# A change to a kernel

A Trainium2 kernel in raw Bass. Each change is traced through the code before it is run; then its result is given, and at the end why.

## The inputs

From the reference program:

~~~python
kernel_name = 'mk_recurrent_d1_jaxref_r4_6749d9'
~~~

The reference program's inputs, by name, type and shape:

~~~text
L0_attn_x: float32 [8, 512, 512]
L0_attn_Wq: float32 [512, 512]
L0_attn_bq: float32 [512]
L0_attn_Wk: float32 [512, 512]
L0_attn_bk: float32 [512]
L0_attn_Wv: float32 [512, 512]
L0_attn_bv: float32 [512]
L0_attn_Wo: float32 [512, 512]
L0_attn_bo: float32 [512]
L0_ffn_SU_ug: float32 [512]
L0_ffn_SU_dp: float32 [2048]
L0_ffn_Wscale_ug: float32 [4096]
L0_ffn_Wscale_dp: float32 [512]
L0_ffn_W_up: float32 [2048, 512]
L0_ffn_W_gate: float32 [2048, 512]
L0_ffn_W_down: float32 [512, 2048]
~~~

## The kernel

This version passes the check below. Parts that the changes do not touch are left out, as marked.

~~~python
from contextlib import ExitStack
import concourse.bass as bass
from concourse import mybir
F32 = mybir.dt.float32
F16 = mybir.dt.float16
BF16 = mybir.dt.bfloat16
I32 = mybir.dt.int32
ALU = mybir.AluOpType
ACT = mybir.ActivationFunctionType
AX_X = mybir.AxisListType.X
REDUCE_MAX = bass.bass_isa.ReduceOp.max
P = 128
CHUNKS, T, D = 8, 512, 512
F = 2048
HEAD_DIM = D // 16
KB = D // P
TB = T // P
NI = F // P
BLOCKS = F // 512
# ... lines 20 to 22 left out
TINY = 27
TINY_ROOT = 77
TINY_SQUARE = 2.0 ** -100
EXPONENT = 0x7F800000
BK, BV, BQ, SU_UG, SU_DP, WS_GATE, WS_UP = 0, 4, 8, 12, 16, 32, 48
VECS = 64
K, V, Q, O = range(4)
# ... lines 30 to 39 stand in the diff
    with ExitStack() as ctx:
        def sb(name, shape, dt=F32):
            return ctx.enter_context(nc.sbuf_tensor(name, shape, dt))
        def sem(name):
            return ctx.enter_context(nc.semaphore(name))
# ... lines 45 to 47 left out
        ug_raw = w_ug[:, :].rearrange("p (m b k n) -> p m b k n", m=2, b=BLOCKS, k=KB)
        ug = w_ug[:, :].bitcast(F16).rearrange("p (m b k s n) -> p m b k s n", m=2, b=BLOCKS, k=KB, s=2)
        down_raw = w_down[:, :].rearrange("p (k n) -> p k n", k=NI)
        down = w_down[:, :].bitcast(F16).rearrange("p (k s n) -> p k s n", k=NI, s=2)
        x_ln = sb("x_ln", [P, TB, D])
        x_res = sb("x_res", [P, TB, D])
        xt = sb("xt", [P, 2, KB, T], F16)
# ... lines 55 to 57 left out
        ctx_f = sb("ctx_f", [P, KB, T])
        ctx_s = sb("ctx_s", [P, 2, KB, T], F16)
        scratch = sb("scratch", [P, 4096])
# ... lines 61 to 70 stand in the diff
                    ctx_s[:, :, :, :].rearrange("p s k n -> p (s k n)").bitcast(F32)
                    .rearrange("p (k n) -> p k n", k=KB),
                    x_res[:, :, :], x_res[:, :, :]]
        vec = sb("vec", [P, VECS])
        row = sb("row", [P, 2, D])
        bo_row, ws_dp_row = row[:, 0, :], row[:, 1, :]
        ident = sb("ident", [P, P])
# ... lines 78 to 85 stand in the diff
        s_ug, i_ug = sb("s_ug", [P, 2]), sb("i_ug", [P, 2])
        coef_ug = sb("coef_ug", [P, 2, KB])
        bound = sb("bound", [P, NI])
# ... lines 89 to 91 left out
        coef_down = sb("coef_down", [P, NI])
        s_d, i_d = sb("s_d", [P, 1]), sb("i_d", [P, 1])
# ... lines 94 to 98 left out
        ctx_max, ctx_max_all = sb("ctx_max", [P, KB + 1]), sb("ctx_max_all", [P, 1])
        s_c, i_c, o_out = sb("s_c", [P, 1]), sb("i_c", [P, 1]), sb("o_out", [P, 1])
        ring = [ctx.enter_context(nc.psum_tensor(f"ring{i}", [P, 512], F32)) for i in range(4)]
# ... lines 102 to 107 stand in the diff
        dve_step = sem("dve_step")
        halves_set, ones_set = sem("halves_set"), sem("ones_set")
        attn_squared = sem("attn_squared")
        squared, normed = sem("squared"), sem("normed")
        norms_read, norms_ready = sem("norms_read"), sem("norms_ready")
        pool_passed, dve_passed = sem("pool_passed"), sem("dve_passed")
        max_ready, max_all_ready = sem("max_ready"), sem("max_all_ready")
        attn_bounded, pool_step = sem("attn_bounded"), sem("pool_step")
        attn_hi, attn_split = sem("attn_hi"), sem("attn_split")
        flown = sem("flown")
        hada_done, ffn_hi, ffn_split = sem("hada_done"), sem("ffn_hi"), sem("ffn_split")
        coef_ready = sem("coef_ready")
        var_ready, rstd_ready = sem("var_ready"), sem("rstd_ready")
        xn_ready, xp_done, xt_hi, xt_ready = sem("xn_ready"), sem("xp_done"), sem("xt_hi"), sem("xt_ready")
        qkv_done = sem("qkv_done")
        k_evicted, v_evicted, q_evicted = sem("k_evicted"), sem("v_evicted"), sem("q_evicted")
        v_used, ctx_made = sem("v_used"), sem("ctx_made")
        ctx_max_ready, ctx_max_all_ready, ctx_split = sem("ctx_max_ready"), sem("ctx_max_all_ready"), sem("ctx_split")
        gate_done, up_done = sem("gate_done"), sem("up_done")
        silu_ready, up_read, h_ready, down_step = sem("silu_ready"), sem("up_read"), sem("h_ready"), sem("down_step")
        z_ready, gate_ready = sem("z_ready"), sem("gate_ready")
        o_done, o_read, out_ready = sem("o_done"), sem("o_read"), sem("out_ready")
        def flat_attn(m):
# ... lines 131 to 137 stand in the diff
        def _(sp):
            def load_x_ln(c):
                sp.dma_start(x_ln[:, :, :], tokens(c)).then_inc(x_ln_loaded, 16)
            def load_x_res(c):
                sp.dma_start(x_res[:, :, :], tokens(c)).then_inc(x_res_loaded, 16)
            def store(c):
                for t in range(TB):
                    sp.wait_ge(out_ready, 4 * c + t + 1)
                    sp.dma_start(out[c, t * P:(t + 1) * P, :], x_res[:, t, :]).then_inc(out_stored, 16)
# ... lines 147 to 153 stand in the diff
            load_attn(V, wv_t)
            load_attn(Q, wq_t)
# ... lines 156 to 169 stand in the diff
            with sp.Fori(0, CHUNKS - 2) as c:
                sp.wait_ge(xp_done, 4 * c + 8)
                load_x_ln(c + 2)
# ... lines 173 to 178 left out
        def _(pool):
            pool.memset(minus_half[:, :], -0.5).then_inc(halves_set, 1)
            pool.memset(half[:, :], 0.5).then_inc(halves_set, 1)
            pool.wait_ge(halves_set, 2)
            def rstd_of(n):
                pool.wait_ge(var_ready, n + 1)
                pool.tensor_tensor(rstd[:, :], var_eps[:, :], minus_half[:, :], ALU.pow).then_inc(rstd_ready, 1)
            def ctx_max_of(c):
                pool.wait_ge(ctx_max_ready, c + 1)
                pool.sem_inc(pool_passed, 1)
                pool.partition_all_reduce(ctx_max_all[:, :], ctx_max[:, KB:KB + 1], P, REDUCE_MAX) \
                    .then_inc(ctx_max_all_ready, 1)
            def weight_max(n, a, b):
                pool.wait_ge(max_ready, n + 1)
                pool.partition_all_reduce(amax_all[:, a:b], amax[:, a:b], P, REDUCE_MAX) \
                    .then_inc(max_all_ready, 1)
            def attn_bound(m):
# ... lines 196 to 199 left out
                pool.tensor_tensor(amax_all[:, m:m + 1], amax_all[:, m:m + 1], half[:, 0:1], ALU.pow) \
                    .then_inc(attn_bounded, 1)
            rstd_of(0)
# ... lines 203 to 213 stand in the diff
                ctx_max_of(c)
                rstd_of(c + 1)
            ctx_max_of(CHUNKS - 1)
        @block.scalar
        def _(act):
            def split_attn(m):
                for k in range(KB):
                    act.activation(w_attn[:, m, HI, k, :], raw_attn[m][:, k, :], ACT.Copy,
                                   scale=s_attn[:, m:m + 1]).then_inc(attn_hi, 1)
            def xt_high(c):
                for k in range(KB):
                    act.wait_ge(xp_done, 4 * c + k + 1)
                    act.activation(xt[:, HI, k, :], ring[k][:, :], ACT.Copy).then_inc(xt_hi, 1)
            def square_attn(m):
                act.wait_ge(attn_raw_loaded[m], 16)
                if m:
                    act.wait_ge(attn_squared, m)
                act.activation(unkept if m != O else unkept_o, flat_attn(m), ACT.Square, accum_out=amax[:, m:m + 1]) \
# ... lines 232 to 251 stand in the diff
                                act.wait_ge(v_used, 4 * c + f)
                            act.activation(v_sb[:, :], bank[:, :], ACT.Identity,
                                           bias=vec[:, BV + f:BV + f + 1], scale=unscale).then_inc(v_evicted, 1)
                            continue
                        e, r, b, done = (e_k, r_k, BK, k_evicted) if m == K else (e_q, r_q, BQ, q_evicted)
                        if not (isinstance(c, int) and c == 0 and f == 0):
                            act.wait_ge(ctx_made, 4 * c + f)
# ... lines 259 to 285 stand in the diff
                    if first and i == 12:
                        act.wait_ge(coef_ready, 6)
                        split_attn(O)
            def silu_outs(c):
# ... lines 290 to 312 stand in the diff
            with act.Fori(1, CHUNKS - 1) as c:
                evict_qkv(c)
# ... lines 315 to 321 left out
        def _(dve):
            class Chain:
                def __init__(self, counter, base):
                    self.counter, self.base, self.n = counter, base, 0
                def after(self, ins):
                    self.n += 1
                    ins.then_inc(self.counter, 1)
                    dve.wait_ge(self.counter, self.base + self.n)
            prep = Chain(prep_step, 0)
            def pow2(chain, src, factor, scale, inverse, least=TINY):
                t = pw[:, 0:src.free_size()]
                chain.after(dve.tensor_scalar(t, src, factor, None, ALU.mult))
                chain.after(dve.tensor_scalar(t.bitcast(I32), t.bitcast(I32), EXPONENT, None, ALU.bitwise_and))
                chain.after(dve.tensor_scalar(inverse.bitcast(I32), t.bitcast(I32), float(least << 23),
                                              -float(TOP << 23), ALU.max, ALU.add))
                chain.after(dve.tensor_scalar(scale.bitcast(I32), inverse.bitcast(I32), -1.0,
                                              float(254 << 23), ALU.mult, ALU.add))
            def absmax(dst, src):
                return dve.tensor_reduce(dst, src, AX_X, ALU.max, apply_absolute_value=True)
# ... lines 341 to 348 stand in the diff
                for t in range(TB):
                    last = dve.bn_aggr(mean_var[:, t, :], stats[:, t, :])
                chain.after(last)
                dve.tensor_scalar(var_eps[:, :], mean_var[:, :, 1], EPS, None, ALU.add).then_inc(var_ready, 1)
# ... lines 353 to 355 left out
            def normalise(t):
                dve.tensor_scalar(x_ln[:, t, :], x_ln[:, t, :], mean_var[:, t, 0:1], rstd[:, t:t + 1],
                                  ALU.subtract, ALU.mult).then_inc(xn_ready, 1)
            def xt_low(c):
                for k in range(KB):
                    dve.wait_ge(xt_hi, 4 * c + k + 1)
                    dve.tensor_tensor(xt[:, LO, k, :], ring[k][:, :], xt[:, HI, k, :], ALU.subtract) \
                        .then_inc(xt_ready, 1)
            def attention(c, chain, between=()):
                for f in range(KB):
                    if 0 < f <= len(between):
                        between[f - 1]()
                    dve.wait_ge(k_evicted, 4 * c + f + 1)
                    chain.after(dve.scalar_tensor_tensor(e_k[:, :], e_k[:, :], 1.0, r_k[:, :], ALU.min, ALU.add))
                    dve.wait_ge(v_evicted, 4 * c + f + 1)
                    dve.tensor_tensor(e_k[:, :], e_k[:, :], v_sb[:, :], ALU.mult).then_inc(v_used, 1)
                    dve.wait_ge(v_used, 4 * c + f + 1)
                    dve.tensor_tensor_scan(r_k[:, :], e_k[:, :], e_k[:, :], 0.0, ALU.add, ALU.bypass)
                    dve.wait_ge(q_evicted, 4 * c + f + 1)
                    chain.after(dve.scalar_tensor_tensor(e_q[:, :], e_q[:, :], 1.0, r_q[:, :], ALU.min, ALU.add))
                    dve.tensor_tensor(ctx_f[:, f, :], e_q[:, :], r_k[:, :], ALU.mult).then_inc(ctx_made, 1)
                    dve.wait_ge(ctx_made, 4 * c + f + 1)
                    last = absmax(ctx_max[:, f:f + 1], ctx_f[:, f, :])
                chain.after(last)
                dve.tensor_reduce(ctx_max[:, KB:KB + 1], ctx_max[:, 0:KB], AX_X, ALU.max).then_inc(ctx_max_ready, 1)
# ... lines 381 to 388 left out
            def split_ctx(f, chain):
                chain.after(dve.tensor_scalar(ctx_s[:, HI, f, :], ctx_f[:, f, :], s_c[:, 0:1], None, ALU.mult))
                dve.scalar_tensor_tensor(ctx_s[:, LO, f, :], ctx_f[:, f, :], s_c[:, 0:1], ctx_s[:, HI, f, :],
                                         ALU.mult, ALU.subtract).then_inc(ctx_split, 1)
            def hidden(c, i, chain):
                dve.wait_ge(silu_ready, 16 * c + i + 1)
                dve.wait_ge(up_done, 16 * c + i + 1)
                if not (isinstance(c, int) and c == 0 and i == 0):
                    dve.wait_ge(h_ready, 16 * c + i)
# ... lines 398 to 407 stand in the diff
                dve.scalar_tensor_tensor(gate_g[:, t % 2, :], down_ps[t][:, :], i_d[:, 0:1], ws_dp_row,
                                         ALU.mult, ALU.mult).then_inc(z_ready, 1)
            def outputs(c, chain):
                gate_argument(c, 0)
                gate_argument(c, 1)
                for t in range(TB):
# ... lines 414 to 425 left out
                    dve.tensor_tensor(x_res[:, t, :], x_res[:, t, :], s_f, ALU.add).then_inc(out_ready, 1)
            def feed_forward(c, chain, last):
# ... lines 428 to 438 left out
                        normalise(i - 9)
                if not last:
# ... lines 441 to 454 stand in the diff
                    if i == 11:
                        prepare_o()
# ... lines 457 to 465 left out
            def weight_scale(m):
                dve.wait_ge(attn_bounded, m + 1)
                pow2(prep, amax_all[:, m:m + 1], MARGIN, s_attn[:, m:m + 1], i_attn[:, m:m + 1], TINY_ROOT)
                dve.tensor_scalar(i_attn[:, m:m + 1], i_attn[:, m:m + 1], 1.0 if m == O else 1.0 / X_SCALE,
                                  None, ALU.mult).then_inc(coef_ready, 1)
            def split_attn(m):
                for k in range(KB):
                    dve.wait_ge(attn_hi, 4 * m + k + 1)
                    dve.scalar_tensor_tensor(w_attn[:, m, LO, k, :], raw_attn[m][:, k, :], s_attn[:, m:m + 1],
                                             w_attn[:, m, HI, k, :], ALU.mult, ALU.subtract).then_inc(attn_split, 1)
# ... lines 476 to 486 left out
            def fly_columns(g):
                cols = down_raw[:, :, g * P:(g + 1) * P]
                prep.after(butterfly(cols, fly_cols, 4))
                prep.after(butterfly(fly_cols, cols, 8))
            def fly_four(raw, done):
                if done:
                    dve.wait_ge(flown, done)
                prep.after(butterfly(raw, fly_rows, 1))
                butterfly(fly_rows, raw, 2).then_inc(flown, 1)
# ... lines 496 to 547 stand in the diff
            prep.after(dve.tensor_scalar(bound[:, :], bound[:, :], su2[:, 0:1], float(D), ALU.mult, ALU.mult))
            prep.after(dve.tensor_tensor(bound[:, :], bound[:, :], norms[:, 0:NI], ALU.mult))
# ... lines 550 to 552 left out
            absmax(amax[:, M_COEF:M_COEF + 1], coef_down[:, :]).then_inc(max_ready, 1)
            dve.wait_ge(max_all_ready, 2)
# ... lines 555 to 557 left out
            for m, w in ((GATE, WS_GATE), (UP, WS_UP)):
                prep.after(dve.tensor_scalar(coef_ug[:, m, :], vec[:, SU_UG:SU_UG + KB], s_ug[:, m:m + 1],
                                             None, ALU.mult))
                dst = gate_out if m == GATE else up_out
                prep.after(dve.tensor_scalar(dst[:, :], vec[:, w:w + NI], i_ug[:, m:m + 1],
                                             D ** -0.5 / X_SCALE, ALU.mult, ALU.mult))
            dve.tensor_tensor(up_out[:, :], up_out[:, :], s_h[:, :], ALU.mult).then_inc(coef_ready, 1)
# ... lines 565 to 591 stand in the diff
            with dve.Fori(1, CHUNKS - 1) as c:
                chain = Chain(dve_step, c * steps - (steps - before))
# ... lines 594 to 600 left out
        def _(pe):
            def product(bank, pairs):
                for n, (lhs, rhs) in enumerate(pairs):
                    mm = pe.matmul(bank[:, :], lhs, rhs, start=(n == 0), stop=(n == len(pairs) - 1))
                return mm
            def transposes(c):
                pe.wait_ge(xn_ready, 4 * c + 4)
                for k in range(KB):
                    if not (isinstance(c, int) and c == 0):
                        if k % 2 == 0:
                            pe.wait_ge(silu_ready, 16 * c - 1 + k // 2)
                        else:
                            pe.wait_ge(up_read, 16 * c - 1 + k // 2)
                    for t in range(TB):
                        mm = pe.transpose(ring[k][:, t * P:(t + 1) * P], x_ln[:, t, k * P:(k + 1) * P], ident[:, :])
# ... lines 616 to 622 stand in the diff
                        mm = pe.matmul(down_ps[0][:, at + n:at + n + 1], squares[:, u % 2, k, n * P:(n + 1) * P],
                                       ones[:, :], start=(k == 0), stop=(k == KB - 1))
# ... lines 625 to 631 stand in the diff
                        if n < 4:
                            if not (isinstance(c, int) and c == 0):
                                pe.wait_ge(o_read, 4 * c - 4 + n + 1)
# ... lines 635 to 649 stand in the diff
            def gate_or_up(c, i, m):
# ... lines 651 to 665 stand in the diff
                else:
                    pe.wait_ge(silu_ready if m == GATE else up_read, 16 * c + i - 1)
                cols = slice(i % 4 * P, (i % 4 + 1) * P)
                pairs = []
                for k in range(KB):
                    w_hi, w_lo = ug[:, m, i // 4, k, HI, cols], ug[:, m, i // 4, k, LO, cols]
                    pairs += [(w_hi, xt[:, HI, k, :]), (w_hi, xt[:, LO, k, :]), (w_lo, xt[:, HI, k, :])]
                product(ring[(12 + n) % 4], pairs).then_inc(gate_done if m == GATE else up_done, 1)
# ... lines 674 to 687 stand in the diff
                mm.then_inc(down_step, 1)
            def out_product(c, last):
                pe.wait_ge(ctx_split, 4 * c + 4)
                if isinstance(c, int) and c == 0:
                    pe.wait_ge(attn_split, 16)
                for t in range(TB):
                    if not last:
                        pe.wait_ge(xt_ready, 4 * c + 4 + t + 1)
                    elif t % 2 == 0:
                        pe.wait_ge(silu_ready, 16 * c + 15 + t // 2)
                    else:
                        pe.wait_ge(up_read, 16 * c + 15 + t // 2)
                    cols = slice(t * P, (t + 1) * P)
                    pairs = []
                    for f in range(KB):
                        c_hi, c_lo = ctx_s[:, HI, f, cols], ctx_s[:, LO, f, cols]
# ... lines 704 to 730 stand in the diff
                    gate_or_up(c, i, UP)
                    if i >= 1:
                        down_product(c, i - 1)
                if not last:
                    transposes(c + 1)
# ... lines 736 to 755 stand in the diff
                transposes(1)
                down_product(0, NI - 1)
                out_product(0, False)
            pe.wait_ge(ident_loaded, 16)
            transposes(0)
# ... lines 761 to 767 stand in the diff
            with pe.Fori(1, CHUNKS - 1) as c:
                qkv(c)
# ... lines 770 to 772 left out
def kernel(**inputs):
# ... lines 774 to 776 left out
    def part(name):
        return np.asarray(inputs[name])
    def by_partition(v):
        return np.asarray(v).reshape(-1, P).T
    hadamard = np.ones((1, 1), np.float32)
    while hadamard.shape[0] < P:
        hadamard = np.block([[hadamard, hadamard], [hadamard, -hadamard]])
# ... lines 784 to 804 left out
~~~

## The check

Each version is built for the chip and then run in the instruction-level simulator with its race detector on. The run must end, and the outputs must be finite and agree with the reference within bounds. A version can fail by a data race, a semaphore race, a deadlock, NaN or inf, wrong values, a read of memory that it has not written, or a refusal by the build. The simulator fills memory that was never written with NaN and refuses most reads of bytes that still belong to an earlier tile. The race detector takes semaphore waits and drains, with what follows from them, as order. Queue order serves between TensorE's matmuls and transposes, except in the row-tile case below; on another engine it does not order a compute instruction's write after an earlier compute instruction's read, whatever the distance. It also counts as data races, when nothing orders them, two engines on one PSUM bank and 32-partition quadrant, reads included; two matmuls from different row tiles of one tiling mode into one bank and quadrant; and two Pool instructions in which different Q7 cores both read or both write the same 16 partitions, the cores being counted from each operand's start partition. A wait on an engine's compute instruction covers its earlier compute instructions. Most reads of SBUF or PSUM bytes last written under another tensor's name are refused, padding included.

## Change 1, to the kernel above

~~~diff
--- before.py
+++ after.py
@@ -30,10 +30,10 @@
 M_SU, M_GATE, M_UP, M_DOWN, M_COEF = range(4, 9)
 MAXIMA = 9
 GATE, UP = 0, 1
+UNITS = [(b, m) for b in range(BLOCKS) for m in (GATE, UP)]
 GROUPS = NI // KB
-UNITS = [(0, GATE), (0, UP)] + [(g, None) for g in range(GROUPS)] \
-    + [(b, m) for b in range(1, BLOCKS) for m in (GATE, UP)]
-ROOTS = 2 * NI + KB
+EARLY = 2
+AHEAD = EARLY * KB
 MARGIN = 1.02
 HI, LO = 0, 1
 def build(nc, x, wk_t, wv_t, wq_t, wo_t, gate_t, up_t, down_t, vecs, rows, ident_in, hada_in, out):
@@ -61,10 +61,12 @@
         silu = scratch[:, 0:1024].rearrange("p (r n) -> p r n", r=2)
         gate_g = scratch[:, 1024:2048].rearrange("p (r n) -> p r n", r=2)
         h_s = scratch[:, 2048:3072].bitcast(F16).rearrange("p (r s n) -> p r s n", r=2, s=2)
+        h_first = ctx_s[:, :, :, :].rearrange("p s k n -> p (s k n)").rearrange("p (r s n) -> p r s n", r=KB, s=2)
         h_f = scratch[:, 3072:3584]
         s_f = scratch[:, 3584:4096]
         squares = scratch[:, 0:2048].bitcast(BF16).rearrange("p (r k n) -> p r k n", r=2, k=KB)
         unkept = scratch[:, 2048:3072].bitcast(BF16)
+        unkept_down = scratch[:, 3072:4096].bitcast(BF16)
         unkept_o = ctx_s[:, 0, :, :].rearrange("p k n -> p (k n)").bitcast(BF16)
         fly = x_ln[:, :, :].rearrange("p t n -> p (t n)")
         raw_attn = [ctx_f[:, :, :],
@@ -78,8 +80,9 @@
         hada = sb("hada", [P, P])
         amax = sb("amax", [P, MAXIMA])
         amax_all = sb("amax_all", [P, MAXIMA])
-        norms = sb("norms", [P, ROOTS])
-        half = sb("half", [P, ROOTS])
+        norms = sb("norms", [P, 2 * NI])
+        down_sums = sb("down_sums", [P, GROUPS])
+        half = sb("half", [P, 2 * NI])
         ones = sb("ones", [P, 1], BF16)
         pw = sb("pw", [P, NI])
         s_attn, i_attn = sb("s_attn", [P, 4]), sb("i_attn", [P, 4])
@@ -102,6 +105,9 @@
         down_ps = [ctx.enter_context(nc.psum_tensor(f"down{i}", [P, 512], F32)) for i in range(TB)]
         ident_loaded, consts_loaded = sem("ident_loaded"), sem("consts_loaded")
         attn_raw_loaded = [sem(f"attn_raw_loaded{m}") for m in range(4)]
+        x_first_loaded = [sem(f"x_first_loaded{t}") for t in range(TB)]
+        down_loaded = [sem(f"down_loaded{g}") for g in range(GROUPS)]
+        down_squared, down_bounded = sem("down_squared"), sem("down_bounded")
         unit_loaded = [sem(f"unit_loaded{u}") for u in range(len(UNITS))]
         x_ln_loaded, x_res_loaded, out_stored = sem("x_ln_loaded"), sem("x_res_loaded"), sem("out_stored")
         prep_step = sem("prep_step")
@@ -131,7 +137,12 @@
             return raw_attn[m].rearrange("p k n -> p (k n)")
         block = ctx.enter_context(nc.Block())
         def part_at(b, m):
-            return (2 * b + m) * KB + (NI if b else 0)
+            return (2 * b + m) * KB + (NI if b >= EARLY else 0)
+        def early_bank(n):
+            return down_ps[1 + n % 3]
+        def h_slot(c, i):
+            return h_first[:, i] if isinstance(c, int) and c == 0 and i < KB else h_s[:, i % 2]
+        DOWN_AT = part_at(EARLY - 1, UP) + KB
         def tokens(i):
             return x[i, :, :].rearrange("(t p) d -> p t d", p=P)
         @block.sync
@@ -147,7 +158,8 @@
                 sp.wait_ge(out_stored, 64 * c + 64)
             def load_attn(m, w):
                 sp.dma_start(raw_attn[m], w.rearrange("(k p) n -> p k n", p=P)).then_inc(attn_raw_loaded[m], 16)
-            load_x_ln(0)
+            for t in range(TB):
+                sp.dma_start(x_ln[:, t, :], x[0, t * P:(t + 1) * P, :]).then_inc(x_first_loaded[t], 16)
             sp.dma_start(ident[:, :], ident_in).then_inc(ident_loaded, 16)
             load_attn(K, wk_t)
             sp.dma_start(vec[:, :], vecs).then_inc(consts_loaded, 16)
@@ -156,14 +168,16 @@
             sp.dma_start(hada[:, :], hada_in).then_inc(consts_loaded, 16)
             sp.dma_start(row[:, :, :], rows.partition_broadcast(P)).then_inc(consts_loaded, 16)
             for u, (b, m) in enumerate(UNITS):
-                if m is None:
-                    dst, src = down_raw[:, 4 * b:4 * b + 4, :], down_t[b * 512:(b + 1) * 512, :]
-                else:
-                    dst, src = ug_raw[:, m, b, :, :], (gate_t, up_t)[m][:, b * 512:(b + 1) * 512]
-                sp.dma_start(dst, src.rearrange("(k p) n -> p k n", p=P)).then_inc(unit_loaded[u], 16)
+                src = (gate_t, up_t)[m][:, b * 512:(b + 1) * 512]
+                sp.dma_start(ug_raw[:, m, b, :, :], src.rearrange("(k p) n -> p k n", p=P)) \
+                    .then_inc(unit_loaded[u], 16)
+            for g in range(GROUPS):
+                src = down_t[g * 512:(g + 1) * 512, :]
+                sp.dma_start(down_raw[:, KB * g:KB * g + KB, :], src.rearrange("(k p) n -> p k n", p=P)) \
+                    .then_inc(down_loaded[g], 16)
             sp.wait_ge(attn_split, 12)
             load_attn(O, wo_t)
-            sp.wait_ge(flown, len(UNITS))
+            sp.wait_ge(flown, len(UNITS) + GROUPS)
             load_x_ln(1)
             sp.wait_ge(attn_split, 16)
             load_x_res(0)
@@ -203,11 +217,15 @@
             for m in (K, V, Q):
                 attn_bound(m)
             weight_max(0, M_SU, M_SU + 1)
-            ctx_max_of(0)
             pool.wait_ge(norms_read, 1)
             pool.tensor_tensor(norms[:, :], norms[:, :], half[:, :], ALU.pow).then_inc(norms_ready, 1)
-            weight_max(1, M_GATE, M_DOWN + 1)
+            weight_max(1, M_GATE, M_UP + 1)
             weight_max(2, M_COEF, M_COEF + 1)
+            weight_max(3, M_DOWN, M_DOWN + 1)
+            pool.wait_ge(max_all_ready, 4)
+            pool.tensor_tensor(amax_all[:, M_DOWN:M_DOWN + 1], amax_all[:, M_DOWN:M_DOWN + 1], half[:, 0:1],
+                               ALU.pow).then_inc(down_bounded, 1)
+            ctx_max_of(0)
             attn_bound(O)
             rstd_of(1)
             with pool.Fori(1, CHUNKS - 1) as c:
@@ -232,20 +250,25 @@
                     .then_inc(attn_squared, 1)
             def square(u):
                 b, m = UNITS[u]
-                raw = down_raw[:, 4 * b:4 * b + 4, :] if m is None else ug_raw[:, m, b, :, :]
                 act.wait_ge(unit_loaded[u], 16)
                 if u >= 2:
                     act.wait_ge(normed, u - 1)
-                act.activation(squares[:, u % 2, :, :], raw, ACT.Square).then_inc(squared, 1)
+                act.activation(squares[:, u % 2, :, :], ug_raw[:, m, b, :, :], ACT.Square).then_inc(squared, 1)
+            def square_down(g):
+                act.wait_ge(down_loaded[g], 16)
+                if g:
+                    act.wait_ge(down_squared, g)
+                act.activation(unkept_down, down_raw[:, KB * g:KB * g + KB, :].rearrange("p k n -> p (k n)"),
+                               ACT.Square, accum_out=down_sums[:, g:g + 1]).then_inc(down_squared, 1)
             def evict_qkv(c, units=()):
                 units = list(units)
                 for f in range(KB):
                     for j, m in enumerate((K, V, Q)):
                         n = 3 * f + j
                         bank = ring[n % 4]
+                        if units:
+                            square(units.pop(0))
                         act.wait_ge(qkv_done, 12 * c + n + 1)
-                        if n and units:
-                            square(units.pop(0))
                         unscale = i_attn[:, m:m + 1]
                         if m == V:
                             if not (isinstance(c, int) and c == 0 and f == 0):
@@ -259,27 +282,32 @@
                         act.activation(e[:, :], bank[:, :], ACT.Exp, bias=vec[:, b + f:b + f + 1], scale=unscale)
                         act.activation(r[:, :], bank[:, :], ACT.Relu, bias=vec[:, b + f:b + f + 1],
                                        scale=unscale).then_inc(done, 1)
-                for u in units:
-                    square(u)
             def split_part(b, m):
                 for k in range(KB):
-                    act.wait_ge(hada_done, part_at(b, m) + k + 1)
-                    act.activation(ug[:, m, b, k, HI, :], ring[k][:, :], ACT.Copy,
+                    n = part_at(b, m) + k
+                    act.wait_ge(hada_done, n + 1)
+                    bank = early_bank(n) if b < EARLY else ring[k]
+                    act.activation(ug[:, m, b, k, HI, :], bank[:, :], ACT.Copy,
                                    scale=coef_ug[:, m, k:k + 1]).then_inc(ffn_hi, 1)
             def silu_gates(c):
                 first = isinstance(c, int) and c == 0
                 for i in range(NI):
-                    if first and i == 4:
+                    if first and i in (1, 2):
+                        split_part(1, i - 1)
+                    if first and i == 5:
                         act.wait_ge(coef_ready, 5)
-                        split_down()
-                        split_part(1, GATE)
-                        split_part(1, UP)
+                    if first and 5 <= i < 8:
+                        split_down(i - 5)
+                    if first and i == AHEAD:
+                        split_down(3)
+                        split_part(2, GATE)
+                        split_part(2, UP)
                     act.wait_ge(gate_done, 16 * c + i + 1)
                     if not (isinstance(c, int) and c == 0 and i < 2):
                         act.wait_ge(up_read, 16 * c + i - 1)
                     act.activation(silu[:, i % 2, :], ring[(12 + 2 * i) % 4][:, :], ACT.Silu,
                                    scale=gate_out[:, i:i + 1]).then_inc(silu_ready, 1)
-                    if first and i % 4 in (1, 2) and 1 <= i // 4 < BLOCKS - 1:
+                    if first and i > AHEAD and i % 4 in (1, 2) and i // 4 < BLOCKS - 1:
                         split_part(i // 4 + 1, i % 4 - 1)
                     if first and i == 8:
                         square_attn(O)
@@ -290,23 +318,25 @@
                 for t in range(TB):
                     act.wait_ge(z_ready, 4 * c + t + 1)
                     act.activation(gate_g[:, t % 2, :], gate_g[:, t % 2, :], ACT.Silu).then_inc(gate_ready, 1)
-            def split_down():
-                for k in range(NI):
-                    act.wait_ge(hada_done, 2 * KB + k + 1)
-                    act.activation(down[:, k, HI, :], down_ps[k % 4][:, :], ACT.Copy,
+            def split_down(g):
+                for k in range(KB * g, KB * g + KB):
+                    act.wait_ge(hada_done, DOWN_AT + k + 1)
+                    act.activation(down[:, k, HI, :], early_bank(DOWN_AT + k)[:, :], ACT.Copy,
                                    scale=coef_down[:, k:k + 1]).then_inc(ffn_hi, 1)
-            for m in (K, V, Q):
-                square_attn(m)
-                if m == K:
-                    xt_high(0)
+            square_attn(K)
+            xt_high(0)
             for m in (K, V, Q):
                 act.wait_ge(coef_ready, m + 1)
                 split_attn(m)
+                if m != Q:
+                    square_attn(m + 1)
             act.wait_ge(consts_loaded, 48)
             evict_qkv(0, range(len(UNITS)))
             act.wait_ge(coef_ready, 4)
             split_part(0, GATE)
             split_part(0, UP)
+            for g in range(GROUPS):
+                square_down(g)
             silu_gates(0)
             xt_high(1)
             silu_outs(0)
@@ -341,8 +371,11 @@
             def flat(ap):
                 return ap.rearrange("p k n -> p (k n)")
             def ln_stats(c, chain):
-                dve.wait_ge(x_ln_loaded, 16 * c + 16)
+                if not (isinstance(c, int) and c == 0):
+                    dve.wait_ge(x_ln_loaded, 16 * c)
                 for t in range(TB):
+                    if isinstance(c, int) and c == 0:
+                        dve.wait_ge(x_first_loaded[t], 16)
                     last = dve.bn_stats(stats[:, t, :], x_ln[:, t, :])
                 chain.after(last)
                 dve.sem_inc(dve_passed, 1)
@@ -398,10 +431,11 @@
                 dve.scalar_tensor_tensor(h_f, ring[(13 + 2 * i) % 4][:, :], up_out[:, i:i + 1], silu[:, i % 2, :],
                                          ALU.mult, ALU.mult).then_inc(up_read, 1)
                 dve.wait_ge(up_read, 16 * c + i + 1)
-                if not (isinstance(c, int) and c == 0 and i < 2):
+                h = h_slot(c, i)
+                if not (isinstance(c, int) and c == 0 and i < KB + 2):
                     dve.wait_ge(down_step, 16 * c + i - 1)
-                chain.after(dve.tensor_copy(h_s[:, i % 2, HI, :], h_f))
-                dve.tensor_tensor(h_s[:, i % 2, LO, :], h_f, h_s[:, i % 2, HI, :], ALU.subtract).then_inc(h_ready, 1)
+                chain.after(dve.tensor_copy(h[:, HI, :], h_f))
+                dve.tensor_tensor(h[:, LO, :], h_f, h[:, HI, :], ALU.subtract).then_inc(h_ready, 1)
             def gate_argument(c, t):
                 if t == 0:
                     dve.wait_ge(down_step, 16 * c + 16)
@@ -441,14 +475,14 @@
                     xt_low(c + 1)
                 outputs(c, chain)
             def first_feed_forward(chain):
-                for i in range(4, NI):
+                for i in range(AHEAD, NI):
                     hidden(0, i, chain)
                     if i % 4 == 0 and i // 4 < BLOCKS - 1:
                         fly_part(i // 4 + 1, GATE)
                         fly_part(i // 4 + 1, UP)
                     if i % 4 in (1, 2) and i // 4 < BLOCKS - 1:
                         split_part(i // 4 + 1, i % 4 - 1)
-                    if i == 7:
+                    if i == 10:
                         ctx_scale(0, chain)
                     if i == 10:
                         ln_stats(1, chain)
@@ -496,52 +530,50 @@
             def fly_part(b, m):
                 fly_four(ug_raw[:, m, b, :, :], part_at(b, m) // KB)
             def fly_down(g):
-                fly_four(down_raw[:, KB * g:KB * g + KB, :], 2 + g)
+                fly_four(down_raw[:, KB * g:KB * g + KB, :], 2 * EARLY + g)
             def split_down(g):
                 for k in range(KB * g, KB * g + KB):
-                    dve.wait_ge(ffn_hi, 2 * KB + k + 1)
-                    dve.scalar_tensor_tensor(down[:, k, LO, :], down_ps[k % 4][:, :], coef_down[:, k:k + 1],
+                    dve.wait_ge(ffn_hi, DOWN_AT + k + 1)
+                    dve.scalar_tensor_tensor(down[:, k, LO, :], early_bank(DOWN_AT + k)[:, :], coef_down[:, k:k + 1],
                                              down[:, k, HI, :], ALU.mult, ALU.subtract).then_inc(ffn_split, 1)
             def split_part(b, m):
                 for k in range(KB):
                     n = part_at(b, m) + k
                     dve.wait_ge(ffn_hi, n + 1)
-                    dve.scalar_tensor_tensor(ug[:, m, b, k, LO, :], ring[k][:, :], coef_ug[:, m, k:k + 1],
+                    bank = early_bank(n) if b < EARLY else ring[k]
+                    dve.scalar_tensor_tensor(ug[:, m, b, k, LO, :], bank[:, :], coef_ug[:, m, k:k + 1],
                                              ug[:, m, b, k, HI, :], ALU.mult, ALU.subtract).then_inc(ffn_split, 1)
             dve.memset(ones[:, :], 1.0).then_inc(ones_set, 1)
             ln_stats(0, prep)
             ln_scale(0, prep)
             for t in range(TB):
                 normalise(t)
+            weight_scale(K)
             xt_low(0)
-            for m in (K, V, Q):
+            split_attn(K)
+            for m in (V, Q):
                 weight_scale(m)
                 split_attn(m)
             dve.wait_ge(consts_loaded, 48)
             absmax(amax[:, M_SU:M_SU + 1], vec[:, SU_UG:SU_UG + KB]).then_inc(max_ready, 1)
             def columns(g):
-                for u in range(2, 2 + GROUPS):
-                    dve.wait_ge(unit_loaded[u], 16)
-                dve.wait_ge(squared, 2 + GROUPS)
+                if g == 0:
+                    dve.wait_ge(down_squared, GROUPS)
+                    dve.wait_ge(flown, 2 * EARLY)
                 fly_columns(g)
-            def part(m):
-                dve.wait_ge(unit_loaded[m], 16)
-                dve.wait_ge(squared, m + 1)
-                fly_part(0, m)
+            def part(b, m):
+                dve.wait_ge(squared, 2 * b + m + 1)
+                fly_part(b, m)
+            def read_norms():
+                dve.wait_ge(normed, len(UNITS))
+                dve.tensor_scalar(norms[:, :], down_ps[0][:, 0:2 * NI], MARGIN, TINY_SQUARE, ALU.mult, ALU.max) \
+                    .then_inc(norms_read, 1)
             chain = Chain(dve_step, 0)
-            attention(0, chain, (lambda: part(GATE), lambda: part(UP), lambda: columns(0)))
-            dve.wait_ge(normed, len(UNITS))
-            n_ps = down_ps[0]
-            prep.after(dve.tensor_copy(norms[:, 0:2 * NI], n_ps[:, 0:2 * NI]))
-            prep.after(dve.tensor_reduce(norms[:, 2 * NI:ROOTS],
-                                         n_ps[:, 2 * NI:2 * NI + 16].rearrange("p (g n) -> p n g", g=GROUPS),
-                                         AX_X, ALU.add))
-            dve.tensor_scalar(norms[:, :], norms[:, :], MARGIN, TINY_SQUARE, ALU.mult, ALU.max).then_inc(norms_read, 1)
-            columns(1)
+            attention(0, chain, (lambda: part(0, GATE), lambda: part(0, UP), lambda: part(1, GATE)))
+            read_norms()
             dve.wait_ge(norms_ready, 1)
-            prep.after(dve.tensor_reduce(amax[:, M_GATE:M_UP + 1], norms[:, 0:2 * NI].rearrange("p (m i) -> p m i", m=2),
-                                         AX_X, ALU.max))
-            dve.tensor_reduce(amax[:, M_DOWN:M_DOWN + 1], norms[:, 2 * NI:ROOTS], AX_X, ALU.max).then_inc(max_ready, 1)
+            dve.tensor_reduce(amax[:, M_GATE:M_UP + 1], norms[:, :].rearrange("p (m i) -> p m i", m=2),
+                              AX_X, ALU.max).then_inc(max_ready, 1)
             dve.wait_ge(max_all_ready, 1)
             prep.after(dve.tensor_tensor(su2[:, :], amax_all[:, M_SU:M_SU + 1], amax_all[:, M_SU:M_SU + 1], ALU.mult))
             prep.after(dve.tensor_tensor(bound[:, :], vec[:, WS_GATE:WS_GATE + NI], vec[:, WS_UP:WS_UP + NI], ALU.mult))
@@ -565,27 +597,43 @@
             dve.wait_ge(coef_ready, 4)
             split_part(0, GATE)
             split_part(0, UP)
+            part(1, UP)
+            columns(0)
+            prep.after(dve.tensor_reduce(amax[:, M_DOWN:M_DOWN + 1], down_sums[:, :], AX_X, ALU.add))
+            dve.tensor_scalar(amax[:, M_DOWN:M_DOWN + 1], amax[:, M_DOWN:M_DOWN + 1], MARGIN, TINY_SQUARE,
+                              ALU.mult, ALU.max).then_inc(max_ready, 1)
+            hidden(0, 0, chain)
+            split_part(1, GATE)
+            columns(1)
+            hidden(0, 1, chain)
+            split_part(1, UP)
             dve.wait_ge(max_all_ready, 3)
+            dve.wait_ge(down_bounded, 1)
             prep.after(dve.tensor_tensor(pw[:, 4:5], amax_all[:, M_COEF:M_COEF + 1],
                                          amax_all[:, M_DOWN:M_DOWN + 1], ALU.mult))
-            pow2(prep, pw[:, 4:5], F ** 0.5, s_d[:, :], i_d[:, :])
+            pow2(prep, pw[:, 4:5], (F * P) ** 0.5, s_d[:, :], i_d[:, :])
             prep.after(dve.tensor_scalar(coef_down[:, :], coef_down[:, :], s_d[:, 0:1], None, ALU.mult))
             dve.tensor_scalar(i_d[:, :], i_d[:, :], F ** -0.5, None, ALU.mult).then_inc(coef_ready, 1)
             columns(2)
-            hidden(0, 0, chain)
+            hidden(0, 2, chain)
             columns(3)
-            hidden(0, 1, chain)
-            for g in range(GROUPS):
-                fly_down(g)
-                if g:
-                    split_down(g - 1)
-            fly_part(1, GATE)
-            split_down(GROUPS - 1)
-            hidden(0, 2, chain)
             hidden(0, 3, chain)
-            split_part(1, GATE)
-            fly_part(1, UP)
-            split_part(1, UP)
+            fly_down(0)
+            hidden(0, 4, chain)
+            fly_down(1)
+            split_down(0)
+            fly_down(2)
+            hidden(0, 5, chain)
+            split_down(1)
+            fly_down(3)
+            split_down(2)
+            split_down(3)
+            fly_part(2, GATE)
+            hidden(0, 6, chain)
+            fly_part(2, UP)
+            hidden(0, 7, chain)
+            split_part(2, GATE)
+            split_part(2, UP)
             first_feed_forward(chain)
             before = chain.n
             steps = before + 1
@@ -616,7 +664,7 @@
                     mm.then_inc(xp_done, 1)
             def norm(u):
                 b, m = UNITS[u]
-                at = 2 * NI + 4 * b if m is None else m * NI + 4 * b
+                at = m * NI + 4 * b
                 pe.wait_ge(squared, u + 1)
                 for n in range(4):
                     for k in range(KB):
@@ -625,7 +673,8 @@
                 mm.then_inc(normed, 1)
             def qkv(c, units=()):
                 units = list(units)
-                pe.wait_ge(xt_ready, 4 * c + 4)
+                if not (isinstance(c, int) and c == 0):
+                    pe.wait_ge(xt_ready, 4 * c + 4)
                 for f in range(KB):
                     for j, m in enumerate((K, V, Q)):
                         n = 3 * f + j
@@ -635,15 +684,18 @@
                         else:
                             before = (n - 4) // 3
                             pe.wait_ge((k_evicted, v_evicted, q_evicted)[(n - 4) % 3], 4 * c + before + 1)
-                        if isinstance(c, int) and c == 0 and f == 0:
-                            pe.wait_ge(attn_split, 4 * j + 4)
                         cols = slice(f * P, (f + 1) * P)
-                        pairs = []
                         for k in range(KB):
+                            if isinstance(c, int) and c == 0 and f == 0:
+                                if m == K:
+                                    pe.wait_ge(xt_ready, k + 1)
+                                pe.wait_ge(attn_split, 4 * m + k + 1)
                             w_hi, w_lo = w_attn[:, m, HI, k, cols], w_attn[:, m, LO, k, cols]
-                            pairs += [(w_hi, xt[:, HI, k, :]), (w_hi, xt[:, LO, k, :]), (w_lo, xt[:, HI, k, :])]
-                        product(ring[n % 4], pairs).then_inc(qkv_done, 1)
-                        if n >= 2 and units:
+                            pe.matmul(ring[n % 4][:, :], w_hi, xt[:, HI, k, :], start=(k == 0), stop=False)
+                            pe.matmul(ring[n % 4][:, :], w_hi, xt[:, LO, k, :], start=False, stop=False)
+                            mm = pe.matmul(ring[n % 4][:, :], w_lo, xt[:, HI, k, :], start=False, stop=(k == KB - 1))
+                        mm.then_inc(qkv_done, 1)
+                        if n >= 1 and units:
                             norm(units.pop(0))
                 for u in units:
                     norm(u)
@@ -651,15 +703,15 @@
                 n = 2 * i + m
                 first = isinstance(c, int) and c == 0
                 b = i // 4
-                if first and i < 2:
-                    pe.wait_ge(ffn_split, part_at(0, UP) + KB)
-                elif first and i == 5:
-                    pe.wait_ge(ffn_split, part_at(1, UP) + 2 + m + 1)
-                elif first and i % 4 == 0:
+                if first and i in (0, KB):
+                    pe.wait_ge(ffn_split, part_at(b, m) + KB)
+                if first and i == AHEAD + 1:
+                    pe.wait_ge(ffn_split, part_at(b, UP) + 2 + m + 1)
+                elif first and i >= AHEAD and i % 4 == 0:
                     pe.wait_ge(ffn_split, part_at(b, UP) + (KB if m == UP else 1))
-                elif first and i % 4 == 2 and 1 <= b < BLOCKS - 1:
+                elif first and i >= AHEAD and i % 4 == 2 and b < BLOCKS - 1:
                     pe.wait_ge(ffn_split, part_at(b + 1, GATE) + m + 1)
-                elif first and i % 4 == 3 and 1 <= b < BLOCKS - 1:
+                elif first and i >= AHEAD and i % 4 == 3 and b < BLOCKS - 1:
                     pe.wait_ge(ffn_split, part_at(b + 1, UP) + 2 + m + 1)
                 elif n < 4:
                     pe.wait_ge((k_evicted, v_evicted, q_evicted)[(8 + n) % 3], 4 * c + (8 + n) // 3 + 1)
@@ -674,14 +726,15 @@
             def down_product(c, i):
                 if i == 0:
                     if isinstance(c, int) and c == 0:
-                        pe.wait_ge(ffn_split, 2 * KB + NI)
+                        pe.wait_ge(ffn_split, DOWN_AT + NI)
                     else:
                         pe.wait_ge(gate_ready, 4 * c)
                 pe.wait_ge(h_ready, 16 * c + i + 1)
+                h = h_slot(c, i)
                 for t in range(TB):
                     cols = slice(t * P, (t + 1) * P)
-                    pairs = ((h_s[:, i % 2, HI, cols], down[:, i, HI, :]), (h_s[:, i % 2, HI, cols], down[:, i, LO, :]),
-                             (h_s[:, i % 2, LO, cols], down[:, i, HI, :]))
+                    pairs = ((h[:, HI, cols], down[:, i, HI, :]), (h[:, HI, cols], down[:, i, LO, :]),
+                             (h[:, LO, cols], down[:, i, HI, :]))
                     for n, (lhs, rhs) in enumerate(pairs):
                         mm = pe.matmul(down_ps[t][:, :], lhs, rhs, start=(i == 0 and n == 0),
                                        stop=(i == NI - 1 and n == 2))
@@ -704,27 +757,29 @@
                         pairs += [(c_hi, w_attn[:, O, HI, f, :]), (c_hi, w_attn[:, O, LO, f, :]),
                                   (c_lo, w_attn[:, O, HI, f, :])]
                     product(ring[t], pairs).then_inc(o_done, 1)
+            def early_hadamard(at, rows):
+                pe.wait_ge(flown, at // KB + 1)
+                for k in range(KB):
+                    if at + k >= 3:
+                        pe.wait_ge(ffn_split, at + k - 2)
+                    pe.matmul(early_bank(at + k)[:, :], hada[:, :], rows[:, k, :], start=True, stop=True) \
+                        .then_inc(hada_done, 1)
             def hadamard(b, m):
+                if b < EARLY:
+                    early_hadamard(part_at(b, m), ug_raw[:, m, b, :, :])
+                    return
                 pe.wait_ge(flown, part_at(b, m) // KB + 1)
                 for k in range(KB):
-                    if b == 0 and m == GATE:
-                        pe.wait_ge(q_evicted, KB)
-                    elif b == 1 and m == GATE:
-                        pe.wait_ge((silu_ready, up_read)[k % 2], 2 + k // 2 + 1)
-                    elif b <= 1 or (m == UP and k >= 2):
+                    if m == UP and (b == EARLY or k >= 2):
                         pe.wait_ge(ffn_split, part_at(b, GATE) + k + 1)
+                    elif b == EARLY:
+                        pe.wait_ge((silu_ready, up_read)[k % 2], AHEAD - 2 + k // 2 + 1)
                     else:
                         pe.wait_ge((silu_ready, up_read)[k % 2], 4 * (b - 1) + (2 if m == UP else k // 2) + 1)
                     pe.matmul(ring[k][:, :], hada[:, :], ug_raw[:, m, b, k, :], start=True, stop=True) \
                         .then_inc(hada_done, 1)
-            def hadamard_down():
-                for g in range(GROUPS):
-                    pe.wait_ge(flown, 2 + g + 1)
-                    for k in range(KB):
-                        if g:
-                            pe.wait_ge(ffn_split, 2 * KB + (g - 1) * KB + k + 1)
-                        pe.matmul(down_ps[k][:, :], hada[:, :], down_raw[:, KB * g + k, :], start=True, stop=True) \
-                            .then_inc(hada_done, 1)
+            def hadamard_down(g):
+                early_hadamard(DOWN_AT + KB * g, down_raw[:, KB * g:KB * g + KB, :])
             def feed_forward(c, last):
                 for i in range(NI):
                     gate_or_up(c, i, GATE)
@@ -736,20 +791,23 @@
                 down_product(c, NI - 1)
                 out_product(c, last)
             def first_feed_forward():
-                for i in range(4):
+                for i in range(AHEAD):
                     gate_or_up(0, i, GATE)
                     gate_or_up(0, i, UP)
-                hadamard_down()
-                down_product(0, 0)
-                down_product(0, 1)
-                hadamard(1, GATE)
-                down_product(0, 2)
-                hadamard(1, UP)
-                down_product(0, 3)
-                for i in range(4, NI):
+                    if i in (0, 1):
+                        hadamard(1, i)
+                    if i >= 4:
+                        hadamard_down(i - 4)
+                for i in range(KB + 2):
+                    down_product(0, i)
+                hadamard(2, GATE)
+                down_product(0, 6)
+                hadamard(2, UP)
+                down_product(0, 7)
+                for i in range(AHEAD, NI):
                     gate_or_up(0, i, GATE)
                     gate_or_up(0, i, UP)
-                    if i >= 5:
+                    if i > AHEAD:
                         down_product(0, i - 1)
                     if i % 4 in (1, 2) and i // 4 < BLOCKS - 1:
                         hadamard(i // 4 + 1, i % 4 - 1)
@@ -761,7 +819,6 @@
             pe.wait_ge(ones_set, 1)
             qkv(0, range(len(UNITS)))
             pe.wait_ge(consts_loaded, 48)
-            pe.wait_ge(norms_read, 1)
             hadamard(0, GATE)
             hadamard(0, UP)
             first_feed_forward()
~~~

### Trace

1. Hunks in order.
- UNITS becomes 8 gate/up units; EARLY=2, AHEAD=8.
- `h_first` views ctx_s; `unkept_down` is scratch 3072:4096. norms and half become [P,32]; `down_sums` [P,4] is new.
- New semaphores: x_first_loaded, down_loaded, down_squared, down_bounded.
- `part_at`, `early_bank` (down_ps[1..3]), `h_slot`, DOWN_AT.
- SP: x split in four, down loads apart, flown target 12.
- Pool: weight_max(3), a pow, ctx_max_of(0) moved later.
- ACT: square_down, squares earlier in evict_qkv, split_part(1) at i=1,2, split_down at 5..8.
- DVE: ln_stats waits, hidden slots, new prologue order, ctx_scale at i=10.
- PE: norm columns, per-k waits in qkv, gate waits, early_hadamard, first_feed_forward.

2. Numbering. part_at gives 0,4,8,12 for b=0,1 and 32,36,40,44 for b=2,3; DOWN_AT = 12+4 = 16, so down uses 16..31. flown order on DVE: parts 0..3, fly_down 4..7 (`2 * EARLY + g`), then 8..11. SP's `len(UNITS) + GROUPS` = 12, matching the 12 flies before load_x_ln(1).

3. x_ln_loaded: chunk 0 no longer increments it. load_x_ln(1) brings 16, and ln_stats(1) waits `16 * c` = 16. load_x_ln(2) waits xp_done 8, which follows ln_stats(1). Counts agree.

4. Does qkv(0) overwrite ring[0] while transposed data is still read? The first matmul waits xt_ready 1, which follows DVE's read of ring[0], itself after xt_hi 1. K's k=3 waits xt_ready 4 before n=1 touches ring[1]. DVE meanwhile reads no ring bank: the same matmul waits attn_split 1, which DVE posts after xt_low. `attn_split, 4 * m + k + 1` ends at 12 for Q. Closed.

5. Could the prologue stall? ACT: square K, xt_high, coef_ready 1, split K, square V. Pool's bound K needs attn_squared 1. DVE's weight_scale(K) needs that bound, then xt_low needs xt_hi, which needs only normalise and transposes. No cycle.

6. Squares and norms. ACT runs square(u) at n=u and waits normed u-1; PE runs norm(u-2) after product u-1, which needs only eviction u-5. norm(u) waits squared u+1, issued before eviction u. DVE's part calls wait squared 1,2,3 at f=1,2,3. Norm columns are m*16+4b, 0..31 in down_ps[0]; each column's four-matmul group closes before the next starts, so the `has_written` clearing over a whole bank, described in the Trainium skill's PSUM page, loses nothing.

7. The removed `pe.wait_ge(norms_read, 1)` protected down_ps[0]. early_bank never yields bank 0; the first overwrite there is down_product(0,0), after h_ready 1, after read_norms on DVE. Closed.

8. early_bank reuse: n and n-3 share a bank. PE waits `ffn_split, at + k - 2`, i.e. split n-3 complete; that split waited ffn_hi for n-3, so ACT's read is also done. The same bank is never read by ACT and DVE at once, because the DVE split waits ffn_hi n+1 and ACT's next visit needs hada_done n+4. down_product(0,0) waits 16+16 = 32. Raw rows under HI are overwritten only after hada_done n+1.

9. Liveness, first trips. PE hadamard(1,GATE) n=11 needs split 9. DVE reaches split_part(1,GATE) after part(1,UP) (squared 4), columns(0) (down_squared 4, posted by ACT before silu_gates) and hidden(0,0), whose products were issued before. ACT splits 8..11 at i=1 before gate_done 2. n=15 needs split 13, after hidden(0,1); both products were issued.

10. Middle trips. hadamard_down(0) n=19 needs split 17: DVE reaches it after hidden(0,4), fly_down(1); ACT does split_down(0) at i=5, after silu 4. hadamard_down(1) n=23 needs 21, after hidden(0,5), products issued. hadamard_down(3) n=31 needs 29: ACT split_down(3) at i=8 comes after silu 7, which needs up_read 6 (hidden 5), and DVE splits 3 before hidden 6. No cycle.

11. Last trips. down_product(0,0..5) needs h_ready 6 and split 32. hidden(0,6) waits down_step 5, hidden(0,7) 6; both come from those products. hadamard(2,GATE) waits silu_ready/up_read 7,7,8,8; rings 0..3 hold i=6,7. UP waits split 33..36. Gate 8 waits 37, up 40; i=9 waits 39, 40; hadamard(3) waits 9.. and split_part(3) sits at i=9,10. Banks match.

12. Do h slots collide? i=0..3 use ctx_s, i=4,5 use h_s 0,1, i=6 reuses slot 0 after down_step 5. raw V lived in ctx_s: ACT's reads precede attn_hi 8, and DVE's own reads are covered by attn_split, which PE waited before the qkv_done behind k_evicted. square_attn(O) writes ctx_s[0] at ACT i=8 after gate_done 9; PE issued products 0..7 earlier, so that wait covers them. ctx_scale is at i=10, after down_step 9. The split_ctx call sites are left out.

13. unkept_down overlaps h_f and s_f: hidden(0,0) follows columns(0), which waits down_squared 4. Successive square_down writes wait down_squared g. Output 2048 bf16 fills 1024 words exactly. down_raw is modified in place only after that same wait; fly_cols waits flown 4.

14. Pool: max_ready runs SU 1, gate/up 2, coef 3, down 4, in DVE order; weight_max(0..3) match. The pow waits max_all_ready 4, so a read of partitions another core wrote is ordered, as the Trainium skill's GPSIMD page requires. ctx_max_of(0) now depends on max_ready 4; DVE needs its result only in ctx_scale at i=10 in the printed calls. No printed line waits for pool_passed.

15. Scale: a column norm squared is at most the total, at most 128 times the largest partition sum; pow2 gets (F*P)**0.5 times its root. The bound holds, so no fp16 overflow. It is looser by about 22, which hi/lo halves absorb; i_d inverts the same power of two.

16. Weighing: no printed line yields a race, cycle or bad value. The riskiest access is the reuse of ctx_s as h slots beside square_attn(O); `act.wait_ge(gate_done, 16 * c + i + 1)` at i=8 closes it. Residual doubt lies in left-out ctx_scale/split_ctx lines. The forecast is a pass.

Verdict before the run: it passes the check (chance of passing: 82 in 100).

### Result

The version passed the check.

## Why change 1 passed

A near version failed with a semaphore race:

~~~text
SemaphoreRace: DVE (I-801) waits for semaphore $106 x_first_loaded >= 16, which can be met by SP (I-52) (incremented it to 16) and also by SP (I-55) (incremented it to 64): on hardware the wait may pass after either.
~~~

From that version to this one:

~~~diff
--- before.py
+++ after.py
@@ -106,5 +106,5 @@
         ident_loaded, consts_loaded = sem("ident_loaded"), sem("consts_loaded")
         attn_raw_loaded = [sem(f"attn_raw_loaded{m}") for m in range(4)]
-        x_first_loaded = sem("x_first_loaded")
+        x_first_loaded = [sem(f"x_first_loaded{t}") for t in range(TB)]
         down_loaded = [sem(f"down_loaded{g}") for g in range(GROUPS)]
         down_squared, down_bounded = sem("down_squared"), sem("down_bounded")
@@ -160,5 +160,5 @@
                 sp.dma_start(raw_attn[m], w.rearrange("(k p) n -> p k n", p=P)).then_inc(attn_raw_loaded[m], 16)
             for t in range(TB):
-                sp.dma_start(x_ln[:, t, :], x[0, t * P:(t + 1) * P, :]).then_inc(x_first_loaded, 16)
+                sp.dma_start(x_ln[:, t, :], x[0, t * P:(t + 1) * P, :]).then_inc(x_first_loaded[t], 16)
             sp.dma_start(ident[:, :], ident_in).then_inc(ident_loaded, 16)
             load_attn(K, wk_t)
@@ -293,6 +293,6 @@
                 first = isinstance(c, int) and c == 0
                 for i in range(NI):
-                    if first and i in (2, 3):
-                        split_part(1, i - 2)
+                    if first and i in (1, 2):
+                        split_part(1, i - 1)
                     if first and i == 5:
                         act.wait_ge(coef_ready, 5)
@@ -376,5 +376,5 @@
                 for t in range(TB):
                     if isinstance(c, int) and c == 0:
-                        dve.wait_ge(x_first_loaded, 16 * t + 16)
+                        dve.wait_ge(x_first_loaded[t], 16)
                     last = dve.bn_stats(stats[:, t, :], x_ln[:, t, :])
                 chain.after(last)
@@ -560,4 +560,5 @@
                 if g == 0:
                     dve.wait_ge(down_squared, GROUPS)
+                    dve.wait_ge(flown, 2 * EARLY)
                 fly_columns(g)
             def part(b, m):
~~~

The easiest place to break is the first load of `x_ln`. The change cuts it into four DMAs that are in flight together, and `bn_stats` reads each block as soon as its own wait passes. Each DMA posts to its own counter, `.then_inc(x_first_loaded[t], 16)`, and DVE waits `dve.wait_ge(x_first_loaded[t], 16)`. Only one DMA can bring that counter to 16, so passing the wait means block t has landed.

The near version put all four DMAs on one `x_first_loaded` and waited for `16 * t + 16`. Its message names the first of these waits, `>= 16`: DMA I-52 can meet it, and so can I-55, which is counted to 64. The rule comes from the message. The Trainium skill's DMA page gives the mechanism: a DMA's 16 is made up of separate engine completions, so increments from several DMAs in flight can fill the count before the awaited one has landed. `bn_stats` could then read part of block 0 too early.

That diff also moves ACT's `split_part(1, ...)` and adds `dve.wait_ge(flown, 2 * EARLY)`. The message does not bear on either. What they alone would change is not run.

On a chip. No chip run of this version is shown, and a pass in the simulator leaves that open.

The trace in hindsight. The forecast was right.

The decisive place was barely examined. Step 1 lists x_first_loaded, and step 3 shows that load_x_ln(1) alone brings `x_ln_loaded` to 16. No step asks whether four DMAs in flight could share a count, which is what the near version got wrong.

The recounts hold: bank reuse `at + k - 2` gives 9, 13, 17, 21 and 29; down_product waits 32; the ring waits are 7, 7, 8, 8; and flown totals 12.

Step 5 rests on left-out lines of `attn_bound`. Step 12 leaves the split_ctx call sites open. The pass settles those doubts for the checker only.

To carry over. When one load is split into several DMAs in flight and each piece is awaited separately, check that each awaited piece has its own semaphore. Rising thresholds on a shared one do not identify which DMA has landed.
